# A change to a kernel

A Trainium2 kernel in raw Bass. Each change is traced through the code before it is run; then its result is given, and at the end why.

## The inputs

From the reference program:

~~~python
kernel_name = 'mk_adaln_attn_ffn_d1_seqx_r4_95f5b3'
~~~

The reference program's inputs, by name, type and shape:

~~~text
x: float32 [64, 64, 256]
condB_deltat: float32 [64]
itok_B_0_2: int32 [64]
L0_cond_amplitudes: float32 [64]
L0_cond_frequencies: float32 [64]
L0_attn_W_qkv: float32 [768, 256]
L0_attn_W_o: float32 [256, 256]
L0_attn_log_gamma: float32 [16]
L0_cond2_W1: float32 [256, 64]
L0_cond2_b1: float32 [64]
L0_cond2_v: float32 [64]
L0_ffn_clip_x: float32 [1]
L0_ffn_clip_down: float32 [1]
L0_ffn_w_gate: float32 [704, 256]
L0_ffn_w_up: float32 [704, 256]
L0_ffn_w_down: float32 [256, 704]
~~~

## The kernel

This version passes the check below. Parts that the changes do not touch are left out, as marked.

~~~python
from contextlib import ExitStack
import numpy as np
import concourse.bass as bass
from concourse import mybir
ALU = mybir.AluOpType
ACT = mybir.ActivationFunctionType
AX = mybir.AxisListType
F32 = mybir.dt.float32
F32R = mybir.dt.float32r
BF16 = mybir.dt.bfloat16
I32 = mybir.dt.int32
I8 = mybir.dt.int8
P = 128
B, S, D = 64, 64, 256
NH, DK = 16, 16
NA = 64
NI = 704
TOK = B * S
DC = D // P
# ... lines 20 to 22 left out
PP = 4
TG = PP * P
G = TOK // TG
NPAIR = TOK // P
IC = -(-NI // P)
LAST = IC - 1
IH = NI - LAST * P
TB = 1024
NB = TOK // TB
U = 2 * LAST + 1
V = LAST + 1
# ... lines 34 to 45 left out
def build(nc, x, x_t, row, kinds, cols, w_qkv_t, w_o_t, w_o, w1, w_gate, w_up, w_down, out):
# ... lines 47 to 52 left out
    with ExitStack() as ctx:
# ... lines 54 to 57 left out
        psum = ctx.enter_context(nc.psum_tensor("psum", [P, 8 * 512], F32))
        bank = [psum[:, 512 * i:512 * i + 512] for i in range(8)]
        arena = sb("arena", [P, NB * U * 512])
# ... lines 61 to 85 left out
        def span(v):
            return 1024 if v < LAST else 512
        def hid_step(n, v):
            return arena[:, bass.ds(512 * (U * n + 2 * v), span(v))]
        hid_q = arena[:, :].bitcast(BF16).rearrange("p (n k) -> p n k", k=1024)
# ... lines 91 to 93 left out
        def raw(rows, cols, dt=F32):
            n = rows * cols * (1 if dt == I8 else 4) // 4
            at_raw[0] += n
            return pooled[:, at_raw[0] - n:at_raw[0]].bitcast(dt).rearrange("p (r d) -> p r d", r=rows)
# ... lines 98 to 102 left out
        assert at[0] <= NB * U * 512
# ... lines 104 to 127 left out
        gT = [sb(f"guT{i}", [P, DC, NI], BF16) for i in range(2)]
        dT = sb("dT", [P, IC, D], BF16)
        d_col = sb("d_col", [P, DC])
        ident = sb("ident", [P, P])
        identb = sb("identb", [P, P], BF16)
# ... lines 133 to 163 left out
        h_max = sb("h_max", [P, NB, V])
# ... lines 165 to 167 left out
        h8 = silu[:, :, :].rearrange("p u k -> p (u k)").bitcast(I8)[:, 0:U * 512].rearrange("p (u k) -> p u k", k=512)
# ... lines 169 to 189 left out
        xT_tr, xT_ok = sem("xT_tr"), sem("xT_ok")
        k_mm, kT_ok, q_mm, q_ok, pmask_ok = (sem(n) for n in ("k_mm", "kT_ok", "q_mm", "q_ok", "pmask_ok"))
        ksq_ok, var_mm, v_mm, v_ok = (sem(n) for n in ("ksq_ok", "var_mm", "v_mm", "v_ok"))
# ... lines 193 to 206 left out
        h8_act, h8_dve, hq_dve, hq_pool, d_mm, dc_ok, fin_ok, out_ok = (
            sem(n) for n in ("h8_act", "h8_dve", "hq_dve", "hq_pool", "d_mm", "dc_ok", "fin_ok", "out_ok"))
        x1_in_ok = [sem(f"x1_in_ok{u}") for u in range(2 * NB)]
        block = ctx.enter_context(nc.Block())
        SMALL = 16 * 2
        S_BANK = [4, 5, 6, 7]
        NS = DC * QR
        Y_BANK = [[bank[4], bank[5]], [bank[6], bank[7]]]
        K_BANK, Q_BANK, V_BANK = bank[0:2], bank[2:4], bank[0:2]
        scratch = bank[0].rearrange("q (i k) -> q i k", k=PP * NH)
        def o_bank(g, h):
            return bank[1 + h if g < G - 1 else 3 + 2 * h]
        def x1T_bank(c):
            return bank[2:4] if c < G - 1 else bank[6:8]
        def pT_bank(c):
            return bank[2] if c < G - 2 else bank[4]
        def w1_bank(c):
            return bank[3] if c < G - 1 else bank[2]
        def sv_bank(c):
            return bank[2] if c < G - 1 else bank[4]
        def pool_bank(c):
            return bank[0:2] if c < G - 1 else bank[3:6:2]
        def gu_bank(i, c):
            return bank[2 + 2 * c if i else 6 + c][:, :].bitcast(BF16)
# ... lines 231 to 242 left out
        def own(n, v):
            return sum(not is_lent(m, w) for m in range(n + 1) for w in range(V if m < n else v)) + 1
        def lent(n, v):
            return sum(is_lent(m, w) for m in range(n + 1) for w in range(V if m < n else v)) + 1
# ... lines 247 to 251 left out
        def before(n, v, steps):
            return divmod(V * n + v - steps, V)
        def silu_tile(n, v):
            return silus[(V * n + v) % len(silus)][:, 0:span(v)]
# ... lines 256 to 261 left out
        def squeezed_by_act(n, v):
            return sum(not dve_squeezes(m, w) for m in range(n + 1) for w in range(V if m < n else v + 1))
        def squeezed_by_dve(n, v):
            return 1 + sum(dve_squeezes(m, w) for m in range(n + 1) for w in range(V if m < n else v + 1))
# ... lines 266 to 270 left out
        def widened_by_pool(n, v):
            return sum(pool_widens(m, w) for m in range(n + 1) for w in range(V if m < n else v + 1))
        def widened_by_dve(n, v):
            return 1 + sum(not pool_widens(m, w) for m in range(n + 1) for w in range(V if m < n else v + 1))
        def wait_widened(engine, n, v):
            if pool_widens(n, v):
                engine.wait_ge(hq_pool, widened_by_pool(n, v))
            else:
                engine.wait_ge(hq_dve, widened_by_dve(n, v))
        @block.sync
        def _(sp):
# ... lines 282 to 294 left out
            for i, w in ((1, w_up), (0, w_gate)):
                sp.dma_start(raw_gu[i][:, 0:LAST, :], w[0:LAST * P, :].rearrange("(i p) d -> p i d", p=P)).then_inc(ld_gu[i], 16)
                for b in range(2):
                    sp.dma_start(raw_gu[i][IH * b:IH * b + IH, LAST, :], w[LAST * P:NI, :]).then_inc(ld_gu[i], 16)
            sp.dma_start(raw_d, w_down.rearrange("(c p) i -> p c i", p=P)).then_inc(ld_d, 16)
            def rows(g):
# ... lines 301 to 315 left out
            rows(2)
            cosines(2)
            for g in range(1, G):
                residuals(g)
                if g + 2 < G:
                    rows(g + 2)
# ... lines 322 to 324 left out
            for u in range(2 * NB):
# ... lines 326 to 331 left out
            for u in range(2 * NB - 2):
                sp.wait_ge(fin_ok, DC * u + DC)
# ... lines 334 to 336 left out
            sp.wait_ge(fin_ok, 4 * (NB - 1) + 1)
            last_out(2 * NB - 2, 1)
            sp.wait_ge(fin_ok, 4 * (NB - 1) + 2)
            last_out(2 * NB - 1, 0)
            sp.wait_ge(fin_pool, 1)
            last_out(2 * NB - 2, 0)
            sp.wait_ge(fin_ok, 4 * (NB - 1) + 3)
            last_out(2 * NB - 1, 1)
            sp.wait_ge(out_ok, 16 * (2 * NB - 2 + 2 * DC))
        @block.gpsimd
        def _(pool):
# ... lines 348 to 362 left out
            for b in range(2):
                half = slice(S * b, S * b + S)
# ... lines 365 to 370 left out
            for part in (slice(0, 2 * PP), slice(2 * PP, NPAIR)):
# ... lines 372 to 412 left out
            for b in range(2):
                half = slice(S * b, S * b + S)
# ... lines 415 to 432 left out
            for n in range(NB):
                for v in range(V):
# ... lines 435 to 437 left out
                    if v == 0 and n < NB - 1:
                        widen_rows(2 * n + 3, 1)
                    if v == LAST and n < NB - 2:
# ... lines 441 to 446 left out
            for n in range(NB):
                for v in range(V):
                    if pool_widens(n, v):
                        m = span(v) // 512
                        wait_squeezed(pool, n, v)
                        pool.tensor_copy(hid_q[:, U * n + 2 * v:U * n + 2 * v + m, 0:512], h8[:, 2 * v:2 * v + m, :]).then_inc(hq_pool, 1)
            pool.wait_ge(scaled, 1)
            pool.wait_ge(x1_in_ok[2 * NB - 2], 16)
# ... lines 455 to 457 left out
        def _(act):
# ... lines 459 to 475 left out
            def gate_weights_last():
                act.wait_ge(gu_tr, 2)
                act.activation(gT[0][:, 1, :], gu_bank(0, 1)[:, 0:NI], ACT.Copy).then_inc(gate_w_ok, 1)
            def down_weights(part):
                act.wait_ge(d_tr, 1)
                if part == 0:
                    act.activation(dT[:, 0:4, :], bank[0][:, :].bitcast(BF16), ACT.Copy).then_inc(dT_ok, 1)
                    return
                last_rows = bank[1][:, :].bitcast(BF16)
                act.activation(dT[:, 4, :], last_rows[:, 0:D], ACT.Copy).then_inc(dT_ok, 1)
                for b in range(2):
                    half = slice(IH * b, IH * b + IH)
                    act.activation(dT[half, LAST, :], last_rows[half, D:2 * D], ACT.Copy).then_inc(dT_ok, 1)
            def k_copies(g, k):
                act.wait_ge(k_mm, DC * g + k + 1)
                act.activation(ksq[:, k, :], K_BANK[k][:, :], ACT.Square).then_inc(ksq_ok, 1)
                act.activation(kT[:, k, :], K_BANK[k][:, :], ACT.Copy).then_inc(kT_ok, 1)
# ... lines 493 to 496 left out
            def y_copy(g, half):
                act.wait_ge(y_mm, 2 * g + half + 1)
                if g == G - 1:
                    act.activation(y_part(y_all, 0, half), y_psum(0, half), ACT.Copy).then_inc(y_act, 1)
                for b in range(2):
                    if g == G - 1 and b == 1:
                        act.wait_ge(y_dve, half + 1)
                    act.activation(y_part(yT, b, half), y_psum(b, half), ACT.Copy).then_inc(yT_ok, 1)
# ... lines 505 to 516 left out
            def hidden_tanh(c):
                act.wait_ge(w1_mm, c + 1)
                act.activation(tanhT, w1_bank(c)[:, 0:TG // 2], ACT.Tanh, bias=b1_col[:, 0:1]).then_inc(tanh_ok, 1)
            def exponents(c):
                act.wait_ge(s_sub, c + 1)
                act.activation(ex[:, :, :], sm[:, :, :], ACT.Exp).then_inc(ex_ok, 1)
            def pooled_rows(c):
                act.wait_ge(pl_mm, c + 1)
                for b in range(2):
                    if c == G - 1:
                        act.wait_ge(pl_ok, G - 1 + b + 1)
                    act.activation(pool_rows(pooledT, c)[:, b], pool_bank(c)[b].rearrange("q (k p j) -> q k p j", k=DC, j=S),
                                   ACT.Copy).then_inc(pl_cp, 1)
            act.wait_ge(consts, 1)
            act.wait_ge(pmask_ok, 1)
            for k in range(DC):
                if k:
                    act.wait_ge(xT_tr, k + 1)
                if k == 0:
                    act.wait_ge(lg_one, 1)
                    act.activation(lg[:, 3, :], lg[:, 2, :], ACT.Ln).then_inc(lg_ln, 1)
                    act.wait_ge(xT_tr, 1)
                act.activation(xT[:, k, :], bank[6 + k][:, :], ACT.Copy).then_inc(xT_ok, 1)
                if k == 0:
                    act.activation(table[:, :], f_col, ACT.Exp)
            act.wait_ge(csr_tr, 1)
            for k in range(2):
                act.activation(cs_rows[:, k, :], bank[4 + k][:, :], ACT.Copy).then_inc(csr_ok, 1)
            act.wait_ge(ld_v, 16)
            act.activation(wT[:, 2, :, :], raw_qkv[:, :, 2 * D:3 * D], ACT.Copy).then_inc(w_ok, 1)
            act.wait_ge(ld_o, 16)
            act.activation(woT[:, :, :], raw_o, ACT.Copy).then_inc(w_ok, 1)
            k_copies(0, 0)
            k_copies(0, 1)
            act.wait_ge(cs_tr, 1)
            act.activation(cs_T[:, :], bank[4][0:2 * NPAIR, 0:P], ACT.Copy).then_inc(csT_ok, 1)
            act.wait_ge(dec_arg, 1)
            act.activation(decay, decay, ACT.Exp).then_inc(dec_exp, 1)
            q_copies(0, 0)
            q_copies(0, 1)
            for g in range(G):
                c = g - 1
                if g + 1 < G and g:
                    next_x(g + 1)
                if g:
                    x1_columns(c, 0)
                    x1_columns(c, 1)
                if g >= 2 and g < G:
                    weights_t(c - 1)
                if g:
                    hidden_tanh(c)
                if g >= 2:
                    pooled_rows(c - 1)
                if g:
                    exponents(c)
                if g == 0:
# ... lines 573 to 583 stand in the diff
                    q_copies(g + 1, 1)
                if g == 0:
                    act.wait_ge(g_sc_ok[1], 1)
                    integers(raw_gu[1], gu_8[1], gu_ints[1], g_inv[:, 1, :], gu_int)
                if g == 1:
                    act.activation(clip_s[:, 0, :], clip, ACT.Exp, scale=-1.0).then_inc(lg_exp, 1)
                    act.wait_ge(d_sc_ok, 1)
                    integers(raw_d, d_8, d_ints[:, :, :], d_amax[:, 1, :], d_int)
                if g == 2:
                    act.wait_ge(g_sc_ok[0], 1)
                    integers(raw_gu[0], gu_8[0], gu_ints[0], g_inv[:, 0, :], gu_int)
            down_weights(1)
            hidden_tanh(G - 1)
            down_weights(0)
            exponents(G - 1)
            weights_t(G - 1)
            pooled_rows(G - 2)
            act.activation(table[:, :], f_col[:, :], ACT.Silu)
            gate_weights_last()
            pooled_rows(G - 1)
            def round_rows(i, k):
                if i == 2:
                    act.wait_ge(xq0_ok, DC)
                elif i > 2:
                    act.wait_ge(xq_ok, i - 2)
                act.activation(q8[:, k, :].rearrange("p (c t) -> p c t", c=DC), pooledT[:, :, 512 * i:512 * i + 512],
                               ACT.Identity, scale=x_sc[:, 4:5]).then_inc(q8_ok, 1)
            act.wait_ge(xs_ok, 1)
            round_rows(1, 1)
            round_rows(2, 0)
            act.wait_ge(gx_ok, 1)
            for n in range(NB):
                for v in range(V):
                    act.wait_ge(g_mm, V * n + v + 1)
                    if V * n + v >= len(silus):
                        made(act, *before(n, v, len(silus)))
                    act.activation(silu_tile(n, v), gate_bank(v), ACT.Silu, scale=gu_x[:, 0, v:v + 1]).then_inc(silu_ok, 1)
                    if is_lent(n, v):
                        act.wait_ge(u_mm, V * n + v + 1)
                        if lent(n, v) > len(ups):
                            act.wait_ge(hl_ok, lent(n, v) - len(ups))
                        act.activation(up_tile(n, v), up_bank(v), ACT.Copy).then_inc(up_ok, 1)
                    if v == 0 and n < NB - 1:
                        round_rows(2 * n + 3, 1)
                    if v == 3 and n < NB - 2:
                        round_rows(2 * n + 4, 0)
            act.wait_ge(hs_ok, 1)
            act.activation(h8[:, 1, :], hid[:, 1, :], ACT.Identity, scale=k_col[:, 0:1]).then_inc(h8_act, 1)
            for n in range(NB):
                for v in range(V):
                    if dve_squeezes(n, v) or n == 0 and v == 0:
                        continue
                    if n:
                        wait_widened(act, n - 1, v)
                    act.activation(h8_flat[:, 1024 * v:1024 * v + span(v)], hid_step(n, v), ACT.Identity,
                                   scale=k_col[:, v:v + 1]).then_inc(h8_act, 1)
            act.wait_ge(dc_ok, 1)
            act.wait_ge(d_mm, 4 * (NB - 1) + 1)
            act.activation(silu_3[:, 0:512], bank[4 * ((NB - 1) % 2)][:, :], ACT.Identity, scale=d_col[:, 0:1]).then_inc(scaled, 1)
        @block.tensor
        def _(pe):
            pe.wait_ge(consts, 1)
            def parts(o, n, hi, lo, w_hi, w_lo, low_ready, signal, stationary_w):
                def mm(w, x, k, start=False, stop=False):
                    return pe.matmul(o, w(k), x(k), start=start, stop=stop) if stationary_w else pe.matmul(o, x(k), w(k), start=start, stop=stop)
                for k in range(n):
                    mm(w_hi, hi, k, start=(k == 0))
                    mm(w_lo, hi, k)
                low_ready()
                for k in range(n):
                    last = mm(w_hi, lo, k, stop=(k == n - 1))
                if signal is not None:
                    last.then_inc(signal, 1)
            def scores(g, c):
# ... lines 658 to 663 left out
                for p in range(PP):
                    for b in range(2):
                        t = p * P + b * S
                        for r in range(QR):
                            if c == 1 and p == 0 and b == 0:
                                pe.wait_ge(dec_done, NS * g + r + 1)
                            rows = slice(32 * r, 32 * r + 32)
                            mm = pe.matmul(bank[S_BANK[r]][S * b:S * b + S, p * P:p * P + P], kT[rows, c, t:t + S], qblk[rows, c, :, t:t + S],
                                           start=True, stop=True)
                            if p == PP - 1 and b == 1:
                                mm.then_inc(s_mm, 1)
            def values(g, half, i, c):
                if i == 0 and c == 0:
                    pe.wait_ge(v_ok, PP * g + (2 * half + 2 if g else PP))
# ... lines 678 to 680 left out
                for odd in range(2):
                    for b in range(2):
                        rows = slice(S * b, S * b + S)
                        for r in range(QR):
                            at_v = (c * QR + r) * 64 + odd * 32
                            last = pe.matmul(Y_BANK[half][b][32 * r:32 * r + 32, at_y:at_y + S], vpad[rows, p, at_v:at_v + 32],
                                             dec[rows, c, r, p, odd * S:odd * S + S], start=(odd == 0), stop=(odd == 1))
                if i == 1 and c == DC - 1:
                    last.then_inc(y_mm, 1)
            def project(g, p):
# ... lines 691 to 695 left out
                tokens = slice(p * P, p * P + P)
                parts(o_bank(g, p // 2)[:, (p % 2) * D:(p % 2) * D + D], DC, lambda c: yT[:, c, tokens], lambda c: yT_lo[:, c, tokens],
                      lambda c: woT[:, c, :], lambda c: woT_lo[:, c, :], lambda: pe.wait_ge(yl_ok, 4 * g + 2 * (p // 2) + 2), o_mm if p % 2 else None, False)
            def pool_tokens(c):
                pe.wait_ge(pT_ok, c + 1)
                def mm(k, p, b):
                    rows = slice(S * b, S * b + S)
                    at_p = k * TG // 2 + p * S
                    return pe.matmul(pool_bank(c)[b][:, at_p:at_p + S], x1[c % 2][rows, p, k * P:k * P + P],
                                     pT[rows, p // 2, (p % 2) * S:(p % 2) * S + S], start=True, stop=True)
                for k in range(DC):
                    for p in range(PP):
                        for b in range(2):
                            last = mm(k, p, b)
# ... lines 710 to 721 left out
            def weights_turn(c):
# ... lines 723 to 725 left out
                elif c == G - 2:
# ... lines 727 to 741 left out
            def hidden_weights():
                pe.wait_ge(ld_o_rows, 16)
                pe.wait_ge(ld_small, SMALL)
                for e in range(DC):
                    for k in range(DC):
                        last = pe.matmul(bank[2][:, e * NA:e * NA + NA], raw_o_rows[:, k, e * P:e * P + P], w1_sb[:, k, :],
# ... lines 748 to 775 left out
            def keep_clock(times, o, w, rows):
                for _ in range(times):
                    pe.matmul(o, w[:, :], rows, start=True, stop=True)
            def gate_up_weights(i, c):
                o = gu_bank(i, c)
                for k in range(IC):
                    n = P if k < LAST else IH
                    last = pe.transpose(o[:, k * P:k * P + n], gu_ints[i][0:n, k, c * P:c * P + P], identb[0:n, 0:n])
                last.then_inc(gu_tr, 1)
            def down_weights(first):
                for k in range(first, first + 2):
                    n = P if k < LAST else IH
                    o = bank[0 if k < 4 else 1][:, :].bitcast(BF16)
                    for c in range(DC):
                        a = (k % 4) * D + c * P
                        last = pe.transpose(o[0:n, a:a + P], d_ints[:, c, k * P:k * P + n], identb[:, :])
                        if k == LAST:
                            last = pe.transpose(o[IH:2 * IH, a:a + P], d_ints[:, c, k * P:k * P + n], identb[:, :])
                if first + 2 == IC:
                    last.then_inc(d_tr, 1)
            def project_x(g, o, s, j, signal):
                cols = slice(j * P, j * P + P)
                parts(o[j][:, :], DC, lambda k: xT[:, k, :], lambda k: xT_lo[:, k, :], lambda k: wT[:, s, k, cols],
                      lambda k: wT_lo[:, s, k, cols], lambda: pe.wait_ge(xl_ok, DC * g + DC), signal, True)
            def project_half(g, o, s, j, step, signal):
                cols = slice(j * P, j * P + P)
# ... lines 802 to 810 left out
            def squares(g, k, half=None):
                if half != 1:
                    pe.wait_ge(ksq_ok, DC * g + k + 1)
                    if k == 0:
                        pe.wait_ge(kT_ok, DC * g + 1)
                for p in range(PP) if half is None else range(2 * half, 2 * half + 2):
                    last = pe.matmul(scratch[:, 0, p * NH + k * HC:p * NH + k * HC + HC], ksq[:, k, p * P:p * P + P], hmask[:, :],
                                     start=True, stop=True)
                if k == DC - 1 and half != 0:
                    last.then_inc(var_mm, 1)
            def project_v(g):
# ... lines 822 to 825 left out
                for j in (0, 1) if g else (1, 0):
                    if g == 0 and j == 0:
                        pe.wait_ge(rs_ok, 1)
                    for p in range(2 * j, 2 * j + 2):
                        tokens = slice(p * P, p * P + P)
                        parts(V_BANK[j][:, (p % 2) * D:(p % 2) * D + D], DC, lambda k: xT[:, k, tokens], lambda k: xT_lo[:, k, tokens],
                              lambda k: wT[:, 2, k, :], lambda k: wT_lo[:, 2, k, :], lambda: None,
                              v_mm if p % 2 else None, False)
            keep_clock(14, bank[3][:, 0:P], ident, ident[:, :])
            pe.wait_ge(cs1_ok, 1)
            for k in range(2):
                for p in range(PP):
                    last = pe.transpose(bank[4 + k][:, p * P:p * P + P], cs[:, k, PP + p:PP + p + 1].to_broadcast([P, P]), ident[:, :])
            last.then_inc(csr_tr, 1)
            keep_clock(2, bank[3][:, 0:P], ident, ident[:, :])
            for k, half in enumerate((rot_left, rot_done)):
                pe.wait_ge(half, 1)
                for p in range(PP):
                    last = pe.transpose(bank[6 + k][:, p * P:p * P + P], xrot[:, p, k * P:k * P + P], ident[:, :])
                last.then_inc(xT_tr, 1)
                keep_clock(4, bank[3][:, 0:P], ident, ident[:, :])
            pe.wait_ge(xT_ok, DC)
            pe.wait_ge(wk_ok, 2)
            for j in range(DC):
                project_x(0, K_BANK, 1, j, k_mm)
            pe.wait_ge(cs_ok, 2)
            pe.wait_ge(csr_ok, 2)
            pe.transpose(bank[4][0:2 * NPAIR, 0:P], cs[:, :, :].rearrange("p k n -> p (k n)"), ident[:, :]).then_inc(cs_tr, 1)
            pe.wait_ge(wl_ok, 1)
            project_x(0, Q_BANK, 0, 0, q_mm)
            squares(0, 0)
            squares(0, 1)
            project_x(0, Q_BANK, 0, 1, q_mm)
            for g in range(G):
                c = g - 1
                scores(g, 0)
                if g == 0:
                    pe.wait_ge(wl_ok, 3)
                project_v(g)
                if g:
                    x1_rows(c)
                scores(g, 1)
                if g == 0:
                    hidden_weights()
                    keep_clock(5, bank[3][:, 0:P], ident, ident[:, :])
                if g >= 2:
                    weights_turn(c - 1)
                if g:
                    hidden_layer(c)
                if g >= 2:
                    pe.wait_ge(v_ok, PP * g + PP)
                    pool_tokens(c - 1)
                if g:
                    score_rows(c)
                if g + 1 < G:
                    def values_pair(half, i):
                        values(g, half, i, 0)
                        values(g, half, i, 1)
# ... lines 884 to 891 stand in the diff
                    project_whole(K_BANK, 1, 0, k_mm)
# ... lines 893 to 898 stand in the diff
                        pe.wait_ge(s_sub, g)
# ... lines 900 to 907 stand in the diff
                else:
                    for half in range(2):
                        for i in range(2):
                            for k in range(DC):
                                values(g, half, i, k)
                            if half == 0 and i == 0:
                                pe.wait_ge(d_int, 1)
                                pe.wait_ge(pl_cp, 2 * c)
                            if half == 0 or i == 0:
                                down_weights(2 * (2 * half + i))
                            if half == 0 and i == 1:
                                hidden_of_x()
                    project(g, 0)
                    hidden_of_y()
                    weights_turn(c)
                    project(g, 1)
            score_rows(G - 1)
            project(G - 1, 2)
            project(G - 1, 3)
            pe.wait_ge(dT_ok, 4)
            pool_tokens(G - 2)
            weights_turn(G - 1)
            pe.wait_ge(gu_int, 2)
            gate_up_weights(0, 0)
            pe.wait_ge(x1_done, 2 * G)
            pool_tokens(G - 1)
            gate_up_weights(0, 1)
            gate_up_weights(1, 0)
            gate_up_weights(1, 1)
            def every_row(o, col, ready, done):
                pe.wait_ge(ready, 1)
                pe.transpose(o[:, 0:P], col.to_broadcast([P, P]), ident[:, :]).then_inc(done, 1)
            pe.wait_ge(pl_cp, 2 * (G - 1))
            every_row(bank[0], x_sc[:, 0:1], xm_ok, xm_all)
            x1_rows(G - 1)
            keep_clock(5, bank[1], identb, gT[0][:, 0, 0:512])
            def first_products():
                pe.wait_ge(gate_w_ok, 1)
                pe.wait_ge(gu_w_ok, 2)
                for half in range(2):
                    if half:
                        pe.wait_ge(xq_ok, 1)
                    for c in range(DC):
                        if half == 0:
                            pe.wait_ge(xq0_ok, c + 1)
                        for i in range(2):
                            o = gate_bank(0) if i == 0 else up_bank(0)
                            if i == 1 and half == 0:
                                if c == 0:
                                    pe.wait_ge(pl_cp, 2 * G)
                                else:
                                    pe.wait_ge(gu_w_ok, 3)
                            mm = pe.matmul(o[:, 512 * half:512 * half + 512], gT[i][:, c, 0:P], xq[:, c, 512 * half:512 * half + 512],
                                           start=(c == 0), stop=(c == DC - 1))
                            if half and c == DC - 1:
                                mm.then_inc((g_mm, u_mm)[i], 1)
            def products(n):
                for v in range(V):
                    if n == 0 and v == 0:
                        first_products()
                        continue
                    for i, done in ((0, g_mm), (1, u_mm)):
                        o = gate_bank(v) if i == 0 else up_bank(v)
                        if v == 0 and i == 0:
                            pe.wait_ge(xq_ok, 2 * n)
                        if n == 0 and v == 1 and i == 1:
                            pe.wait_ge(x1T0_ok, G)
                            pe.wait_ge(x1T1_ok, G)
                        if V * n + v >= 2:
                            m, w = before(n, v, 2)
                            if i == 0:
                                pe.wait_ge(silu_ok, V * m + w + 1)
                            elif is_lent(m, w):
                                pe.wait_ge(up_ok, lent(m, w))
                            else:
                                pe.wait_ge(h_ok, own(m, w))
                        if v < LAST:
                            for half in range(2):
                                if v == 0 and i == 0 and half == 1:
                                    pe.wait_ge(xq_ok, 2 * n + 1)
                                for c in range(DC):
                                    mm = pe.matmul(o[:, 512 * half:512 * half + 512], gT[i][:, c, v * P:v * P + P],
                                                   xq[:, c, TB * n + 512 * half:TB * n + 512 * half + 512], start=(c == 0), stop=(c == DC - 1))
                        else:
                            for c in range(DC):
                                for b in range(2):
                                    mm = pe.matmul(o[IH * b:IH * b + IH, :], gT[i][:, c, LAST * P:NI],
                                                   xq[:, c, TB * n + 512 * b:TB * n + 512 * b + 512], start=(c == 0), stop=(c == DC - 1))
                        mm.then_inc(done, 1)
            for n in range(NB):
                products(n)
            def down(n):
                for v in range(V):
# ... lines 1001 to 1011 stand in the diff
                            pe.wait_ge(hq_dve, half + 1)
# ... lines 1013 to 1029 stand in the diff
            def link(ins):
                count[0] += 1
                ins.then_inc(dve_c, 1)
                dve.wait_ge(dve_c, count[0])
            dve.memset(v_rep[:, :, :], 0.0).then_inc(dve_c, 1)
            count[0] += 1
            dve.memset(vpad, 0.0).then_inc(zeros, 1)
            dve.wait_ge(consts, 1)
            dve.tensor_scalar(steps[:, :], steps[:, :], 0.0, None, ALU.max).then_inc(lg_ok, 1)
            dve.tensor_reduce(pmask[:, :], hmask[:, :].rearrange("p (r o) -> p o r", o=2), AX.X, ALU.add).then_inc(pmask_ok, 1)
            dve.wait_ge(ld_row, 16)
            for b in range(2):
                ins = dve.tensor_copy(dt_b[S * b:S * b + S, :], dt_all[S * b:S * b + S, :, b])
            ins.then_inc(ang_ok, 1)
            dve.wait_ge(ang_ok, 1)
            dve.wait_ge(ld_cols, 16)
            link(dve.tensor_scalar(ang[:, 0, :], dt_b[:, :], f_col, None, ALU.mult))
            link(dve.tensor_scalar(ang[:, 1, :], ang[:, 0, :], 1.0 / TWO_PI, ROUND, ALU.mult, ALU.add))
            link(dve.tensor_scalar(ang[:, 1, :], ang[:, 1, :], -ROUND, None, ALU.add))
            for part in (PI_1, PI_2, PI_3):
                link(dve.scalar_tensor_tensor(ang[:, 0, :], ang[:, 1, :], -part, ang[:, 0, :], ALU.mult, ALU.add))
            link(dve.tensor_scalar(ang[:, 2, :], ang[:, 0, :], 3.1415925, -3.1415925, ALU.min, ALU.max))
            link(dve.tensor_scalar(ang[:, 3, :], ang[:, 2, :], -1.0, None, ALU.mult))
            link(dve.tensor_tensor(ang[:, 3, :], ang[:, 3, :], ang[:, 2, :], ALU.min))
            dve.tensor_scalar(ang[:, 3, :], ang[:, 3, :], np.pi / 2, None, ALU.add).then_inc(ang_ok, 1)
            dve.tensor_scalar(lg[:, 4, :], lg_raw, -1.0, None, ALU.mult).then_inc(lg_abs, 1)
            dve.wait_ge(lg_abs, 1)
            dve.tensor_tensor(lg[:, 1, :], lg[:, 4, :], lg_raw, ALU.max).then_inc(lg_abs, 1)
            dve.wait_ge(ld_k, 16)
            raw_heads = raw_qkv[:, :, D:2 * D].rearrange("p c (h d) -> p c h d", d=DK)
            link(dve.tensor_reduce(mean[:, :, :], raw_heads, AX.X, ALU.add))
            link(dve.tensor_scalar(mean[:, :, :], mean[:, :, :], 1.0 / DK, None, ALU.mult))
            first, rest = slice(0, 2 * PP), slice(2 * PP, NPAIR)
            dve.wait_ge(pow_ok, 1)
            dve.wait_ge(trig_ok, 2)
            dve.tensor_tensor(cs[:, 0, first], a_pow[:, first], ang[:, 5, first], ALU.mult)
            dve.tensor_tensor(cs[:, 1, first], a_pow[:, first], ang[:, 4, first], ALU.mult).then_inc(cs1_ok, 1)
            dve.wait_ge(cs1_ok, 1)
            dve.wait_ge(x0_in, 16)
            cos, sin = (cs[:, i, 0:PP].unsqueeze(2).to_broadcast([P, PP, HW]) for i in range(2))
            left, right = x1[1][:, :, 0:HW], x1[1][:, :, HW:D]
            dve.tensor_tensor(rot[:, 0, :, :], left, cos, ALU.mult)
            dve.tensor_tensor(rot[:, 1, :, :], right, sin, ALU.mult).then_inc(dve_c, 1)
            dve.tensor_tensor(x1[0][:, :, 0:HW], left, sin, ALU.mult)
            dve.wait_ge(lg_exp, 1)
            dve.tensor_scalar(lg[:, 2, :], lg[:, 2, :], 1.0, None, ALU.add).then_inc(lg_one, 1)
            dve.wait_ge(dve_c, count[0] + 1)
            dve.tensor_tensor(xrot[:, :, 0:HW], rot[:, 0, :, :], rot[:, 1, :, :], ALU.subtract).then_inc(rot_left, 1)
            dve.tensor_tensor(x1[0][:, :, HW:D], right, cos, ALU.mult).then_inc(dve_c, 1)
            count[0] += 2
            dve.wait_ge(dve_c, count[0])
            dve.tensor_tensor(xrot[:, :, HW:D], x1[0][:, :, 0:HW], x1[0][:, :, HW:D], ALU.add).then_inc(rot_done, 1)
            dve.wait_ge(rot_done, 1)
            centred = x1[0][:, 0:DC, :]
            heads = centred.rearrange("p c (h d) -> p c h d", d=DK)
            link(dve.tensor_tensor(heads, raw_heads, mean[:, :, :].unsqueeze(3).to_broadcast([P, DC, NH, DK]), ALU.subtract))
            dve.tensor_copy(wT[:, 1, :, :], centred).then_inc(wk_ok, 1)
            dve.wait_ge(wk_ok, 1)
            dve.tensor_tensor(wT_lo[:, 1, :, :], centred, wT[:, 1, :, :].bitcast(F32), ALU.subtract).then_inc(wk_ok, 1)
            for k in range(DC):
                dve.wait_ge(xT_ok, k + 1)
                dve.tensor_tensor(xT_lo[:, k, :], bank[6 + k][:, :], xT[:, k, :].bitcast(F32), ALU.subtract).then_inc(xl_ok, 1)
# ... lines 1092 to 1106 left out
            def gu_weights(i, c):
                dve.wait_ge(gu_tr, (1, 2, 3, 4)[2 * i + c])
                dve.tensor_copy(gT[i][:, c, :], gu_bank(i, c)[:, 0:NI]).then_inc(gu_w_ok, 1)
# ... lines 1110 to 1119 left out
            def decays(g, c):
                for r in range(QR):
# ... lines 1122 to 1124 left out
                    dve.tensor_tensor(dec[:, c, r, :, :], bank[S_BANK[r]].rearrange("q (n k) -> q n k", n=PP), two_heads,
                                      ALU.mult).then_inc(dec_done, 1)
            def residual(g, h):
# ... lines 1128 to 1130 left out
                two = slice(2 * h, 2 * h + 2)
# ... lines 1132 to 1156 left out
            def pooling_setup():
                for h in range(2):
                    rows = slice(NA * h, NA * h + NA)
                    dve.tensor_scalar(v_rep[rows, h, :], ones[rows, 0:S], v_col[rows, 0:1], None, ALU.mult).then_inc(v_rep_ok, 1)
                dve.tensor_copy(identb[:, :], ident[:, :]).then_inc(dve_c, 1)
# ... lines 1162 to 1184 left out
            def scale_v(g, p):
                dve.wait_ge(rs_ok, g + 1)
                dve.wait_ge(v_mm, 2 * g + (p // 2 + 1 if g else 2 - p // 2))
                rows = V_BANK[p // 2][:, (p % 2) * D:(p % 2) * D + D].rearrange("q (n o d) -> q n o d", o=2, d=DK)
                slots = vpad[:, p, :].rearrange("q (n s d) -> q n s d", s=4, d=DK)[:, :, 0:4:3, :]
                norm = rs[:, p * NH:p * NH + NH].rearrange("q (n o) -> q n o", o=2).unsqueeze(3).to_broadcast([P, NH // 2, 2, DK])
                dve.tensor_tensor(slots, rows, norm, ALU.mult).then_inc(v_ok, 1)
# ... lines 1192 to 1218 left out
            for g in range(G):
# ... lines 1220 to 1228 left out
                if g == 0:
# ... lines 1230 to 1232 left out
                    dve.tensor_copy(w1o, bank[2][:, 0:DC * NA]).then_inc(w1o_ok, 1)
# ... lines 1234 to 1245 left out
                elif g == 1:
                    down_scales()
                elif g == 2:
# ... lines 1249 to 1274 left out
            link(dve.tensor_reduce(x_sc[:, 1:2], bank[0][:, 0:P], AX.X, ALU.max))
# ... lines 1276 to 1280 left out
                link(dve.tensor_scalar(half_0[:, k, :], pooledT[:, k, 0:512], x_sc[:, 4:5], None, ALU.mult))
                dve.tensor_copy(xq[:, k, 0:512], half_0[:, k, :]).then_inc(xq0_ok, 1)
            gu_weights(1, 1)
            dve.tensor_scalar(gu_x[:, :, :], g_sc[:, :, :], x_sc[:, 3:4], None, ALU.mult).then_inc(gx_ok, 1)
            for k in range(DC):
                dve.wait_ge(x1T_tr, DC * c + k + 1)
                dve.wait_ge(x1_out, 16 * c)
                dve.tensor_copy(x1T[:, k, :], x1T_bank(c)[k][:, :]).then_inc((x1T0_ok, x1T1_ok)[k], 1)
            def product(n, v):
                dve.wait_ge(silu_ok, V * n + v + 1)
                dve.wait_ge(u_mm, V * n + v + 1)
                dve.tensor_tensor(hid_step(n, v), up_bank(v), silu_tile(n, v), ALU.mult).then_inc(h_ok, 1)
            def largest(n, v):
                made(dve, n, v)
                dve.tensor_reduce(h_max[:, n, v:v + 1], hid_step(n, v), AX.X, ALU.max, apply_absolute_value=True).then_inc(hm_done, 1)
            product(0, 0)
            largest(0, 0)
            product(0, 1)
            product(0, 2)
            largest(0, 1)
            product(0, 4)
            largest(0, 2)
            dve.wait_ge(x1_out, 16 * G)
            for n in range(1, NB):
                if n == 1:
                    largest(0, 3)
                product(n, 0)
                largest(n - 1, 4)
                largest(n - 1, 5)
                product(n, 2)
                largest(n, 0)
                largest(n, 1)
                product(n, 4)
                largest(n, 2)
                if not is_lent(n, 5):
                    product(n, 5)
                largest(n, 3)
            largest(NB - 1, 4)
            largest(NB - 1, 5)
            dve.wait_ge(hm_done, NB * V)
            link(dve.tensor_tensor(h_max[:, :, :], h_max[:, :, :], gu_x[:, 1, :].unsqueeze(1).to_broadcast([P, NB, V]), ALU.mult))
            dve.tensor_reduce(h_sc[:, 0:1], h_max[:, :, :].rearrange("p n v -> p (n v)"), AX.X, ALU.max).then_inc(hm_ok, 1)
            dve.wait_ge(hm_all, 1)
            link(dve.tensor_reduce(h_sc[:, 1:2], bank[6][:, 0:P], AX.X, ALU.max))
            link(dve.tensor_tensor(h_sc[:, 3:4], h_sc[:, 1:2], clip_s[:, 2, 1:2], ALU.mult))
            link(dve.reciprocal(h_sc[:, 4:5], h_sc[:, 3:4]))
            dve.tensor_scalar(k_col[:, :], gu_x[:, 1, :], h_sc[:, 4:5], None, ALU.mult).then_inc(hs_ok, 1)
            dve.wait_ge(hs_ok, 1)
            def squeeze(n, v):
                if n:
                    wait_widened(dve, n - 1, v)
                dve.tensor_scalar(h8_flat[:, 1024 * v:1024 * v + span(v)], hid_step(n, v), k_col[:, v:v + 1], None, ALU.mult).then_inc(h8_dve, 1)
            def widen(n, v):
                m = span(v) // 512
                wait_squeezed(dve, n, v)
                dve.tensor_copy(hid_q[:, U * n + 2 * v:U * n + 2 * v + m, 0:512], h8[:, 2 * v:2 * v + m, :]).then_inc(hq_dve, 1)
# ... lines 1337 to 1343 stand in the diff
            dve.wait_ge(h8_dve, 1)
            dve.tensor_copy(hid_q[:, 0, 0:512], h8[:, 0, :]).then_inc(hq_dve, 1)
            dve.wait_ge(h8_act, 1)
            dve.tensor_copy(hid_q[:, 1, 0:512], h8[:, 1, :]).then_inc(hq_dve, 1)
            squeeze(0, 2)
            widen(0, 1)
            widen(0, 2)
            dve.tensor_scalar(d_col[:, :], d_amax[:, 0, :], h_sc[:, 3:4], None, ALU.mult).then_inc(dc_ok, 1)
            widen(0, 4)
            dve.wait_ge(dc_ok, 1)
# ... lines 1354 to 1365 stand in the diff
        "w_gate": "L0_ffn_w_gate", "w_up": "L0_ffn_w_up", "w_down": "L0_ffn_w_down"}
_ROW = ("condB_deltat", "L0_attn_log_gamma", "L0_ffn_clip_x", "L0_ffn_clip_down")
_COLS = ("L0_cond_frequencies", "L0_cond_amplitudes", "L0_cond2_b1", "L0_cond2_v")
def kernel(**inputs):
    import numpy as _np
    import concourse.bacc as _bacc
    from concourse import mybir as _mybir
    from concourse.bass_utils import run_bass_kernel_spmd as _run
    nc = _bacc.Bacc("TRN2", target_bir_lowering=False, num_devices=1)
    arrays, args = {}, {}
    laid = {"row": _np.concatenate([_np.asarray(inputs[n]).reshape(-1) for n in _ROW]),
            "cols": _np.stack([_np.tile(_np.asarray(inputs[n]).reshape(-1), 2) for n in _COLS], axis=1)}
    for arg, name in [*_INS.items(), ("row", None), ("cols", None)]:
        a = laid[arg] if name is None else _np.asarray(inputs[name])
        a = _np.ascontiguousarray(a.reshape(-1, a.shape[-1]).T if arg.endswith("_t") else a)
        arrays[f"in_{arg}"] = a
        args[arg] = nc.dram_tensor(f"in_{arg}", a.shape, _mybir.dt.from_np(a.dtype), kind="ExternalInput").ap()
    args["out"] = nc.dram_tensor("out_0", (D, TOK), F32, kind="ExternalOutput").ap()
    build(nc, **args)
    r = _run(nc, [arrays], core_ids=[0])
    return _np.ascontiguousarray(_np.asarray(r.results[0]["out_0"]).T).reshape(B, S, D)
~~~

## The check

Each version is built for the chip and then run in the instruction-level simulator with its race detector on. The run must end, and the outputs must be finite and agree with the reference within bounds. A version can fail by a data race, a semaphore race, a deadlock, NaN or inf, wrong values, a read of memory that it has not written, or a refusal by the build. The simulator fills memory that was never written with NaN and refuses most reads of bytes that still belong to an earlier tile. The race detector takes semaphore waits and drains, with what follows from them, as order. Queue order serves between TensorE's matmuls and transposes, except in the row-tile case below; on another engine it does not order a compute instruction's write after an earlier compute instruction's read, whatever the distance. It also counts as data races, when nothing orders them, two engines on one PSUM bank and 32-partition quadrant, reads included; two matmuls from different row tiles of one tiling mode into one bank and quadrant; and two Pool instructions in which different Q7 cores both read or both write the same 16 partitions, the cores being counted from each operand's start partition. A wait on an engine's compute instruction covers its earlier compute instructions. Most reads of SBUF or PSUM bytes last written under another tensor's name are refused, padding included.

## Change 1, to the kernel above

~~~diff
--- before.py
+++ after.py
@@ -573,11 +573,15 @@
                     next_x(1)
                 if g + 1 < G:
                     k_copies(g + 1, 0)
+                    if g:
+                        k_copies(g + 1, 1)
                 y_copy(g, 0)
                 if g + 1 < G:
-                    k_copies(g + 1, 1)
+                    if g == 0:
+                        k_copies(g + 1, 1)
+                y_copy(g, 1)
+                if g + 1 < G:
                     q_copies(g + 1, 0)
-                y_copy(g, 1)
                 if g == G - 1:
                     weights_t(c)
                 if g + 1 < G:
@@ -884,8 +888,9 @@
                     def project_whole(o, s, j, signal):
                         project_half(g + 1, o, s, j, 0, signal)
                         project_half(g + 1, o, s, j, 1, signal)
-                    values_pair(0, 0)
-                    values_pair(0, 1)
+                    if g == 0:
+                        values_pair(0, 0)
+                        values_pair(0, 1)
                     pe.wait_ge(xT_ok, DC * (g + 1) + DC)
                     if g >= 2:
                         pe.wait_ge(pl_cp, 2 * c - 1)
@@ -893,6 +898,9 @@
                     if g >= 2:
                         pe.wait_ge(pl_cp, 2 * c)
                     project_whole(K_BANK, 1, 1, k_mm)
+                    if g:
+                        values_pair(0, 0)
+                        values_pair(0, 1)
                     values_pair(1, 0)
                     values_pair(1, 1)
                     if g:
@@ -900,8 +908,8 @@
                     else:
                         pe.wait_ge(w1o_ok, 1)
                     squares(g + 1, 0)
+                    squares(g + 1, 1)
                     project_whole(Q_BANK, 0, 0, q_mm)
-                    squares(g + 1, 1)
                     project_whole(Q_BANK, 0, 1, q_mm)
                     for p in range(PP):
                         project(g, p)
@@ -1001,11 +1009,7 @@
                     if n or v:
                         wait_widened(pe, n, v)
                     if v == LAST:
-                        for c in range(DC):
-                            for half in range(2):
-                                rows = slice(IH * half, IH * half + IH)
-                                pe.matmul(bank[4 * (n % 2) + 2 * half + c][:, :], dT[rows, LAST, c * P:c * P + P],
-                                          hid_q[rows, U * n + U - 1, 0:512], start=False, stop=True).then_inc(d_mm, 1)
+                        narrow_down(n, True)
                         continue
                     for half in range(2):
                         if n == 0 and v == 0:
@@ -1013,17 +1017,41 @@
                         for c in range(DC):
                             if v == 0 and n >= 2:
                                 pe.wait_ge(fin_ok, 4 * (n - 2) + 2 * half + c + 1)
-                            pe.matmul(bank[4 * (n % 2) + 2 * half + c][:, :], dT[:, v, c * P:c * P + P], hid_q[:, U * n + 2 * v + half, 0:512],
-                                      start=(v == 0), stop=False)
+                            wide_down(n, v, half, c)
+            def wide_down(n, v, half, c):
+                return pe.matmul(bank[4 * (n % 2) + 2 * half + c][:, :], dT[:, v, c * P:c * P + P], hid_q[:, U * n + 2 * v + half, 0:512],
+                                 start=(v == 0), stop=(n == NB - 1 and v == V - 2))
+            def narrow_down(n, stop):
+                for c in range(DC):
+                    for half in range(2):
+                        rows = slice(IH * half, IH * half + IH)
+                        mm = pe.matmul(bank[4 * (n % 2) + 2 * half + c][:, :], dT[rows, LAST, c * P:c * P + P],
+                                       hid_q[rows, U * n + U - 1, 0:512], start=False, stop=stop)
+                        if stop:
+                            mm.then_inc(d_mm, 1)
+            def last_down(n):
+                for v in (0, 1, 2, 3, LAST, V - 2):
+                    wait_widened(pe, n, v)
+                    if v == LAST:
+                        narrow_down(n, False)
+                        continue
+                    for half in range(2):
+                        for c in range(DC):
+                            if v == 0:
+                                pe.wait_ge(fin_ok, 4 * (n - 2) + 2 * half + c + 1)
+                            mm = wide_down(n, v, half, c)
+                            if v == V - 2:
+                                mm.then_inc(d_mm, 1)
+            keep_clock(20, bank[7], identb, gT[0][:, 0, 0:512])
             pe.wait_ge(h_ok, own(NB - 1, V - 1))
             pe.wait_ge(up_ok, lent(NB - 1, LENT[NB - 1][-1]))
             pe.wait_ge(silu_ok, V * NB)
             pe.wait_ge(dT_ok, 4)
-            keep_clock(12, bank[7], identb, gT[0][:, 0, 0:512])
             every_row(bank[6], h_sc[:, 0:1], hm_ok, hm_all)
             keep_clock(5, bank[7], identb, gT[0][:, 0, 0:512])
-            for n in range(NB):
+            for n in range(NB - 1):
                 down(n)
+            last_down(NB - 1)
         @block.vector
         def _(dve):
             count = [0]
@@ -1337,7 +1365,7 @@
             def finish(n, i):
                 half, c = i // DC, i % DC
                 tile = pooledT[:, c, 1024 * n + 512 * half:1024 * n + 512 * half + 512]
-                dve.wait_ge(d_mm, 4 * n + DC * c + half + 1)
+                dve.wait_ge(d_mm, 4 * n + (i if n == NB - 1 else DC * c + half) + 1)
                 dve.wait_ge(x1_in_ok[2 * n + half], 16)
                 dve.scalar_tensor_tensor(tile, bank[4 * (n % 2) + i][:, :], d_col[:, c:c + 1], tile, ALU.mult, ALU.add).then_inc(fin_ok, 1)
             dve.tensor_scalar(h8[:, 0, :], hid[:, 0, :], k_col[:, 0:1], None, ALU.mult).then_inc(h8_dve, 1)
@@ -1354,12 +1382,12 @@
             for n in range(1, NB):
                 squeeze(n, 1)
                 widen(n, 0)
+                widen(n, 2)
                 finish(n - 1, 0)
                 finish(n - 1, 1)
-                widen(n, 2)
+                widen(n, 4)
                 finish(n - 1, 2)
                 finish(n - 1, 3)
-                widen(n, 4)
             for i in range(1, 4):
                 finish(NB - 1, i)
 _INS = {"x": "x", "x_t": "x", "kinds": "itok_B_0_2", "w_qkv_t": "L0_attn_W_qkv", "w_o_t": "L0_attn_W_o", "w_o": "L0_attn_W_o", "w1": "L0_cond2_W1",
~~~

### Trace

1. The hunks, in order.
   - ACT loop: for g≥1, k_copies(g+1,1) moves ahead of y_copy(g,0). For every g<G-1, y_copy(g,1) moves ahead of q_copies(g+1,0). Touches banks 0-7, kT, ksq, yT.
   - PE: values_pair(0,·) moves behind both K projections for g≥1 (banks 0, 1, 4, 5).
   - PE: squares(g+1,1) moves ahead of the first Q projection (bank 0, var_mm).
   - PE down: the bodies become wide_down/narrow_down, and a new last_down(3) uses order 0,1,2,3,5,4 (banks 4-7, d_mm).
   - PE: keep_clock on bank 7 grows from 12 to 20 and moves above four waits.
   - DVE: finish's d_mm count changes for n=3; widen(n,2) and widen(n,4) move ahead of two finishes each.

2. Constants: G=8, DC=2, IC=6, LAST=5, IH=64, NB=4, V=6, U=11. K and V use banks 0-1, Q uses 2-3, scores and Y use 4-7. o_bank is bank 1 (p 0,1) and bank 2 (p 2,3) for g<7.

3. ACT order and deadlock. At g=3 ACT runs k0, k1, y0, y1, q0, q1, and PE issues K0, K1, values 0, values 1, squares 0, squares 1, Q0, Q1. The orders agree. `pe.wait_ge(pl_cp, 2 * c)` (4 at g=3) is met by pooled_rows(c-1), earlier on ACT; xT_ok comes from next_x(g+1), earlier still. At g=0 PE issues values 0, K0, K1, values 1; ACT runs k0, y0, k1, y1, q0. k0 waits for K0, which follows values 0 on PE, and nothing there needs y0. At g=7 only y0 and y1 remain, as before. No printed cycle.

4. Could the earlier k copy overwrite kT or ksq too soon? k_copies waits `k_mm, DC * g + k + 1`. K1 for g+1 is issued on PE after scores(g,1) and the old squares, and the Trainium skill's TensorE page says matmuls finish in program order. The reads are therefore over.

5. squares(g+1,1) writes the k=1 columns of scratch in bank 0. It waits ksq_ok 2(g+1)+2, and squares(·,0) just before it waits kT_ok, so ACT has left bank 0. var_mm still follows both halves. ksq_ok cannot be held by Q0, because q_copies now stands after both k copies.

6. K before values: does the moved values_pair take a needed wait with it? values(g,0,0,0) waits `v_ok, PP * g + 2`, which covered scale_v's reads of bank 0 before K0.
   - For g≥2, `pe.wait_ge(v_ok, PP * g + PP)` before pool_tokens covers both banks.
   - For g=0 the order is kept.
   - At g=1 neither printed line stands ahead of K0. The old wait gave only v_ok≥6, that is p 0 and 1, so bank 1 (p 2 and 3, v_ok 8) already needed another wait before K1. It must lie in hidden_layer, score_rows or project_half, whose deciding lines are left out. A wait ahead of K0 that covers p 2,3 would cover p 0,1 too if scale_v runs in order of p; one inside project_half might be for j=1 only. Open, but not shown to fail.

7. y_copy(g,1) before q_copies(g+1,0): formerly a wait on yT_ok for half 1 covered ACT's earlier read of Q_BANK[0], bank 2, before project(g,2) wrote bank 2. That cover is gone. Does another wait stand there? Lines 691-695 of project are left out. In the old order y_copy(g,0) preceded k_copies(g+1,1), while project(g,0) writes bank 1, which that copy reads. So yT_ok for half 0 never covered bank 1, and ksq_ok covers only the Square, not the following Copy. An explicit wait for kT is therefore implied among the unprinted lines; a matching q_ok wait is plausible but unseen. This stays the main risk.

8. Y writes: values(0) now comes later, after more PE work, so the decays' reads of banks 4-7 can only be further past. yT half 1 is written after y_mm; project(g-1,·), its previous reader, is earlier on PE than those values.

9. Moved keep_clock: is bank 7 still being read? x1T_bank(7) is banks 6-7, and products waits x1T0_ok and x1T1_ok before up_bank(1), so odd v puts up in banks 6-7. pl_cp 2G before up_bank(0) (pool banks 3 and 5), with gu_w_ok 2 for bank 2, fits even v in banks 2-3. Thus v=4 leaves bank 7 alone. v=3 uses it; before (3,5)'s up matmul PE waits up_ok or h_ok for before(3,5,2) = (3,3), which ends that read. v=5 writes one 512-column bank; its definition is not printed, but a slice from the pair's start is bank 6. every_row(bank[6]) remains below the waits, which fits. identb and gT[0] are long written.

10. down for n<3: wide_down has start at v=0 and stop false; narrow_down stops and increments in order (c,half), matching DC*c+half. For n=3, start is at v=0, narrow has stop=False and no increment, and v=4 stops with increments half-outer, c-inner. Counts 13,14,15,16 go to banks 4,5,6,7, which is i=0..3. finish waits 12+i+1: 14,15,16. ACT waits 13 and reads bank 4, the first finished. d_mm still rises by 4 per n.

11. Row tiles: narrow rows 0:64 write banks 4+c and rows 64:128 write banks 6+c, so two row tiles never share a bank. The wide v=4 after them uses all rows, and queue order serves. Accumulation needs no particular term order. first_mm has run in each bank at v=0.

12. last_down's waits: v=0 needs fin_ok 5,6,7,8, given by finish(1,0..3) in DVE's n=2 trip. v=5 then v=4 use separate wait_widened calls, so no wait is lost; a lower count after a higher one is harmless.

13. DVE order: widen(n,2) and widen(n,4) wait only on squeezes, which wait on widen(n-1,·), earlier on DVE or on Pool. The printed ACT loop needs no finish to squeeze (n,4). finish(n-1,·) needs down(n-1), all of whose widens precede. At n=1: squeeze(1,1), widen 0, widen 2, finish(0,0). No cycle. hq_dve stays in order 0,2,4, so counts match; widening overwrites arena slots whose squeeze is waited.

14. Weighing: every printed count closes. The riskiest new access is project(g,2) writing bank 2 against q_copies(g+1,0); no printed line closes it, and the explicit wait implied for bank 1 suggests a twin. K0 at g=1 is the second risk. If either is open, a data race comes first; no other class has support. The forecast leans to a pass.

Verdict before the run: it passes the check (chance of passing: 62 in 100).

### Result

The version failed with a data race.

~~~text
PsumBankConflict: PSUM bank conflict (core 0): PE WRITE(psum) and the earlier DVE READ(psum) both use PSUM bank 0, partitions 0-31, and nothing orders them: the earlier instruction is DVE instruction #107 and engine PE is only synchronized with DVE instructions through #105.
Prior Instruction I-4516 : DVE TensorTensor wait:S[v_mm]>=3 out=[dt.float32@arena_set+2560:[[22528, 128], [64, 8], [48, 2], [1, 16]]] in=[dt.float32@psum_set+256:[[4096, 128], [1, 256]], dt.float32@rs_set+16:[[64, 128], [1, 16], [0, 16]]] op=AluOpType.mult  update:S[v_ok]++1
Current Instruction I-1488 :  PE Matmult wait:S[xT_ok]>=6 out=[dt.float32@psum_set:[[4096, 128], [1, 512]]] in=[dt.float32r@xT_set:[[1024, 128], [1, 512]], dt.float32r@wT_set+512:[[1536, 128], [1, 128]]] start_tensor_calc=True stop_tensor_calc=False tile_size=(128, 128) tile_position=(0, 0) 
~~~

## Trying a fix

Step 6 found this fault. The write waiting xT_ok>=6 is K0 at g=1; DVE #107 is scale_v(1,1), v_mm>=3, reading bank 0 at +256. PE knows DVE only through #105. K0 needs v_ok≥6; one wait for 8 also covers K1's bank 1.

~~~diff
--- before.py
+++ after.py
@@ -892,4 +892,6 @@
                         values_pair(0, 0)
                         values_pair(0, 1)
+                    else:
+                        pe.wait_ge(v_ok, PP * g + PP)
                     pe.wait_ge(xT_ok, DC * (g + 1) + DC)
                     if g >= 2:
~~~

At g=1 the count 8 covers all four scale_v reads before either K projection; for g≥2 it repeats an earlier wait. The stop lies behind project(0,2), which makes step 7's risk less likely. What remains is a deadlock if DVE's left-out g=1 order puts scale_v(1,3) behind something that needs K0, and a later fault in the unreached down phase. Both look less likely than a pass. Chance of passing: 80 in 100.

The patched version passed the check.

The run confirms that with v_ok ≥ 8 ahead of K0 no race is left in the simulator; the patched version was not run on a chip. The patch cures the fault and keeps all of the change. Bank 0 needs only 6, so at g=1 K0 can no longer overlap the `scale_v` calls for p 2 and 3. For g≥2 the line repeats a wait. No run tested whether K1 needs the 8.

## Why change 1 failed

Before the change, `values(1, 0, 0, 0)` stood ahead of the K projection and waited v_ok for p=0 and p=1; that wait moved away with its block. The rule, one PSUM bank and quadrant for one engine at a time, comes from the message and from the Trainium skill's PSUM page. By that page an overlap on a chip raises `PSUM_COLLISION` and gives wrong data, and K could also overwrite V values not yet read.

The trace in hindsight. Step 6 reached the right place and then left it open. It saw that at g=1 "neither printed line stands ahead of K0", yet argued that since v_ok 6 left bank 1 uncovered in the passing code, an unseen wait had to exist and might lie ahead of K0.

That inference was too wide. The printed `project_x` hands `parts` a `low_ready` that waits xl_ok after the high products. If `project_half` does likewise, which is likely but not printed, the wait falls inside K0: too late for K0's first write to bank 0. It would still cover bank 1 before K1 if DVE gives that xl_ok after its reads there. Step 6 was also wrong that the unseen wait "must lie in hidden_layer, score_rows or project_half". Lines 678-680 of `values` are left out too, and a wait there would have moved with the block. The message shows that no wait ahead of K0 on PE, in `hidden_layer` and `score_rows` included, covered the DVE read. Bank 1's safety therefore proved nothing about bank 0.

Step 14 ranked this second, behind project(g,2) against q_copies in bank 2. The patched version keeps that reordering and passes, so the step 7 suspicion was not a fault in the simulator. The forecast of a pass set aside the one trip where no printed wait remained.

To carry over. When a block that holds a semaphore wait is moved behind a write to a PSUM bank, list for each loop trip, the first trips separately, which wait still orders that write after the other engine's reads. That another bank was safe without the moved wait does not show that this bank is, because a wait inside the first product can protect only the later one.
